# A change to a kernel

A Trainium2 kernel in Tile. Each change is traced through the code before it is run; then its result is given, and at the end why.

## The inputs

From the reference program:

~~~python
kernel_name = 'mk_perceiver_d1_seqx_r8_b6b185'
~~~

The reference program's inputs, by name, type and shape:

~~~text
x: float32 [16, 32, 512]
ctx_4096: float32 [16, 512, 512]
L0_xattn_W_lin1: float32 [64, 256]
L0_xattn_b_lin1: float32 [64]
L0_xattn_W_lin2: float32 [64, 256]
L0_xattn_b_lin2: float32 [64]
L0_xattn_W_conv1: float32 [32, 64]
L0_xattn_W_conv2: float32 [64, 64]
L0_xattn_W_conv3: float32 [32, 128]
L0_attn_norm_w: float32 [512]
L0_attn_in_proj_w: float32 [18560, 512]
L0_attn_conv_w: float32 [10240, 4]
L0_attn_conv_b: float32 [10240]
L0_attn_dt_bias: float32 [128]
L0_attn_A_log: float32 [128]
L0_attn_Dp: float32 [128]
L0_attn_gnorm_w: float32 [8192]
L0_attn_out_proj_w: float32 [512, 8192]
L0_ffn_w1q: float32 [1376, 128]
L0_ffn_a1: float32 [2, 512]
L0_ffn_b1: float32 [1376, 2]
L0_ffn_w3q: float32 [1376, 128]
L0_ffn_a3: float32 [2, 512]
L0_ffn_b3: float32 [1376, 2]
L0_ffn_w2q: float32 [512, 344]
L0_ffn_a2: float32 [2, 1376]
L0_ffn_b2: float32 [512, 2]
~~~

## The kernel

This version passes the check below. Parts that the changes do not touch are left out, as marked.

~~~python
from contextlib import ExitStack
import concourse.bass as bass
import concourse.tile as tile
from concourse import mybir
from concourse.masks import make_identity
from concourse._compat import with_exitstack
F32 = mybir.dt.float32
F16 = mybir.dt.float16
BF16 = mybir.dt.bfloat16
I32 = mybir.dt.int32
AF = mybir.ActivationFunctionType
ALU = mybir.AluOpType
AX = mybir.AxisListType
PSUM = bass.MemoryType.PSUM
DRAM = bass.MemoryType.DRAM
P = 128
B = 16
C = 32
D = 512
NBG = 4
M = 4
K = 10
NG = 12
NGRP = -(-D // NG)
NB = 3
QB = NB * K
NJ = NG // NB
NI = NJ * 4
CB = 3
CW = CB * NG * K
CN = CB * NG
BITS = 10
EPS = 1e-5
KR = 10
BIG = float(1 << 24)
SM = 1.0 / float(32.0 ** 0.5)
H_M, G_M, SEQ = 128, 8, 32
D_INNER = 8192
NT = D_INNER // P
TG = NT // G_M
HT = 86
NHT = 16
LR = 18
LEAD = 6
PREP = (49, 46, 42)
SPARE = 3
@with_exitstack
def kernel_body(ctx: ExitStack, tc: tile.TileContext, I, out):
    nc = tc.nc
    const = ctx.enter_context(tc.tile_pool(name="const", bufs=1))
    dram = ctx.enter_context(tc.tile_pool(name="dram", bufs=1, space=DRAM))
    id32 = const.tile([P, P], F32, name="id32")
    make_identity(nc, id32)
    ones = const.tile([P, P], F32, name="ones")
    nc.vector.memset(ones, 1.0)
    xt = const.tile([P, NBG, D], F32, name="xt")
    def rstd_steps(pool, dst, var, k, key):
        t = pool.tile([P, k], F32, tag="rs_t", name=f"rst_{key}")
        nc.vector.tensor_scalar(t, var, EPS, None, ALU.add)
        s = pool.tile([P, k], F32, tag="rs_s", name=f"rss_{key}")
        nc.scalar.activation(s, t, AF.Ln)
        r = pool.tile([P, k], F32, tag="rs_r", name=f"rsr_{key}")
        nc.scalar.activation(r, s, AF.Exp, scale=-0.5)
        yield
        h = pool.tile([P, k], F32, tag="rs_h", name=f"rsh_{key}")
# ... lines 66 to 69 left out
    def rstd(*args):
        for _ in rstd_steps(*args):
            pass
    def layernorm_steps(pool, dst, src, key):
        st = pool.tile([P, 6], F32, tag="ln_st", name=f"lnst_{key}")
        nc.vector.bn_stats(st, src)
        yield
        mv = pool.tile([P, 2], F32, tag="ln_mv", name=f"lnmv_{key}")
        nc.vector.bn_aggr(mv, st)
        r = pool.tile([P, 1], F32, tag="ln_r", name=f"lnr_{key}")
        yield from rstd_steps(pool, r, mv[:, 1:2], 1, key)
        nc.vector.tensor_scalar(dst, src, mv[:, 0:1], r, ALU.subtract, ALU.mult)
    def layernorm(*args):
        for _ in layernorm_steps(*args):
            pass
    U = const.tile([P, NBG, D], F32, name="U")
    def scan_input(pool, sq, q):
        u = U[:, q]
        yield from layernorm_steps(pool, u, xt[:, q], f"s{q}")
        nc.vector.tensor_tensor(xt[:, q], xt[:, q], u, ALU.add)
        ms = pool.tile([P, 1], F32, tag="ms", name=f"ms{q}")
        nc.scalar.activation(sq, u, AF.Square, accum_out=ms)
        yield
        nc.vector.tensor_scalar(ms, ms, 1.0 / D, None, ALU.mult)
        r = pool.tile([P, 1], F32, tag="msr", name=f"msr{q}")
        yield from rstd_steps(pool, r, ms, 1, f"ms{q}")
        nc.vector.tensor_scalar(u, u, r, None, ALU.mult)
        yield
# ... lines 98 to 100 left out
    late = ctx.enter_context(tc.tile_pool(name="late", bufs=1))
# ... lines 102 to 106 left out
class LowRank:
    def __init__(self, nc, tc, const, I):
        self.nc, self.tc, self.I = nc, tc, I
        self.weights = {
            n: const.tile([P, w], BF16, name=f"lb{n}") for n, w in (("1", HT * NHT), ("3", HT * NHT), ("2", D))
        }
        self.values = {n: const.tile([P, D], BF16, name=f"lv{n}") for n in ("1", "3", "2")}
        self.of = [const.tile([LR, 3], F32, name=f"lof{k}") for k in range(2)]
    def masks(self, pool):
        nc = self.nc
        t = pool.tile([LR, 3, 3], F32, name="lmask")
# ... lines 118 to 130 left out
    def split(self, pool, dst, src, of, key):
        nc = self.nc
        n = src.shape[-1]
        for k in range(3):
            p = pool.tile([LR, n], BF16, tag="lp", name=f"lp{key}_{k}")
            nc.vector.tensor_copy(p, src)
            if k < 2:
                nc.vector.tensor_tensor(src, src, p, ALU.subtract)
            if k == 0:
                nc.vector.tensor_scalar(dst, p, of[:, 0:1], None, ALU.mult)
            else:
                nc.vector.scalar_tensor_tensor(dst, p, of[:, k:k + 1], dst, ALU.mult, ALU.add)
    def load(self, pool, width=344):
# ... lines 144 to 147 left out
        for n, t in self.weights.items():
            for c in range(0, t.shape[-1], width):
                cols = slice(c, min(c + width, t.shape[-1]))
                w = pool.tile([LR, width], F32, tag="lw", name=f"lw{n}_{c}")[:, :cols.stop - c]
# ... lines 152 to 155 left out
def node_orders(nc, pool, tmp, ps, X, idx, id32, nid, own, others):
    NX = 3 * B
    N = 4 * B
    mn = pool.tile([NX, 1], F32, name="mn")
    nc.vector.tensor_reduce(mn, X, AX.X, ALU.min)
    mx = pool.tile([NX, 1], F32, name="mx")
    nc.vector.tensor_reduce(mx, X, AX.X, ALU.max)
    rng = pool.tile([NX, 1], F32, name="rng")
    nc.vector.tensor_tensor(rng, mx, mn, ALU.subtract)
    nc.vector.tensor_scalar(rng, rng, 1e-6, None, ALU.add)
    rc = pool.tile([NX, 1], F32, name="rc")
    nc.vector.reciprocal(rc, rng)
    nrng = pool.tile([NX, 1], F32, name="nrng")
    nc.vector.tensor_scalar(nrng, rng, -1.0, None, ALU.mult)
    q0 = pool.tile([NX, 1], F32, name="q0")
    nc.vector.tensor_scalar(q0, rc, float(2 ** BITS - 1), None, ALU.mult)
    top = pool.tile([NX, 1], F32, name="top")
    nc.vector.memset(top, float(2 ** BITS - 1))
    rem = pool.tile([NX, 1], F32, name="rem")
    nc.scalar.activation(rem, q0, AF.Identity, bias=top, scale=nrng)
    scale = pool.tile([NX, 1], F32, name="scale")
    nc.scalar.activation(scale, rem, AF.Identity, bias=q0, scale=rc)
    v = pool.tile([NX, D], F32, name="v")
    nc.vector.tensor_scalar(v, X, mn, scale, ALU.subtract, ALU.mult)
    vi = pool.tile([NX, D], I32, name="vi")
    nc.vector.tensor_copy(vi, v)
    vf = pool.tile([NX, D], F32, name="vf")
    nc.vector.tensor_copy(vf, vi)
    over = pool.tile([NX, D], F32, name="over")
# ... lines 185 to 187 left out
    pt = ps.tile([P, 4, NX], F32, tag="pt", name="pt", bufs=1)
    for c in range(4):
        nc.tensor.transpose(pt[:, c, :], vf[:, c * P:(c + 1) * P], id32[:NX, :NX])
    Q = pool.tile([P, 3, 4, B], I32, name="Q")
# ... lines 192 to 195 left out
    def new(key, n=2 * N):
        made.append(tmp.tile([P, n], I32, tag=key, name=f"{key}_{len(made)}"))
        return made[-1]
    def spread(dst, src):
        for s, mask in ((16, 0x030000FF), (8, 0x0300F00F), (4, 0x030C30C3), (2, 0x09249249)):
            sp = new("sp", 6 * N)[:, :src.shape[-1]]
            nc.vector.scalar_tensor_tensor(sp, src, s, src, ALU.logical_shift_left, ALU.bitwise_or)
            nc.vector.tensor_scalar(dst, sp, mask, None, ALU.bitwise_and)
            src = dst
    def parts(key, j):
        hi = pool.tile([P, 2 * N], I32, name=f"hi{j}")
        nc.vector.tensor_scalar(hi, key, 15, None, ALU.logical_shift_right)
        lo = pool.tile([P, 2 * N], I32, name=f"lo{j}")
# ... lines 209 to 211 left out
        for nm, src, scale in (("KH", hi, float(1 << 26)), ("KL", lo, 1.0)):
            t = pool.tile([P, 4, 2, B], F32, name=f"{nm}{j}")
# ... lines 214 to 219 left out
    def rows(keys, j, copy):
        R = 2 * B
        at = slice(R * j, R * j + R)
        made = []
        for nm, src in zip("hl", keys):
            pr = ps.tile([R, D], F32, tag="pr", name=f"pr{nm}{j}", bufs=2)
# ... lines 226 to 230 left out
            made.append((pr, pool.tile([R, 3, D], BF16, name=f"r{nm}{j}")))
# ... lines 232 to 244 left out
    S = pool.tile([P, 3, N], I32, name="S")
    spread(S.rearrange("p a n -> p (a n)"), q3.rearrange("p a n -> p (a n)"))
    key = pool.tile([P, 2, N], I32, name="key0")
# ... lines 248 to 255 left out
    for _ in rows(parts(key.rearrange("p j n -> p (j n)"), 0), 0, nc.scalar.copy):
        pass
    yield
    H = [pool.tile([P, 2, N], I32, name=f"H{i}") for i in range(3)]
# ... lines 260 to 264 left out
    def every_bit(i, k):
        m = new(f"m{i}")
        nc.vector.tensor_scalar(m, flat[i], 31 - k, 31, ALU.logical_shift_left, ALU.arith_shift_right)
        return m
    def below(i, w, k):
        nc.vector.scalar_tensor_tensor(flat[i], w, (1 << k) - 1, flat[i], ALU.bitwise_and, ALU.bitwise_xor)
    def both(key, a, b, op):
        t = new(key)
        nc.vector.tensor_tensor(t, a, b, op)
        return t
# ... lines 275 to 299 left out
    XX = pool.tile([P, 3, 2 * N], I32, name="XX")
# ... lines 301 to 306 left out
    key = pool.tile([P, 2 * N], I32, name="key1")
# ... lines 308 to 312 left out
def graph_part(nc, tc, cx, I, dram, id32, ones, xt, F0, layernorm_steps, rstd_steps, scan_input):
    cx.enter_context(tc.manual_schedule())
    gc = cx.enter_context(tc.tile_pool(name="gconst", bufs=1))
    keep = cx.enter_context(tc.tile_pool(name="gkeep", bufs=1))
    own = dram.tile([M * B, KR, D], BF16, name="own")
    others = dram.tile([M * B, KR, D], BF16, name="others")
    start = ExitStack()
    kp = start.enter_context(tc.tile_pool(name="keys", bufs=1))
    kt = start.enter_context(tc.tile_pool(name="keys_tmp", bufs=2))
    wp = start.enter_context(tc.tile_pool(name="wprep", bufs=1))
    kps = start.enter_context(tc.tile_pool(name="start_ps", bufs=1, space=PSUM))
    X = kp.tile([3 * B, D], F32, name="X")
    nc.sync.dma_start(out=X, in_=I["coords"])
    def load_x(g):
        nc.sync.dma_start(out=xt[:, g], in_=I["x"][g * P:(g + 1) * P])
    load_x(0)
    loaded = {}
    for L, co in ((1, 32), (2, 64)):
        for n, shape in (("wlA", [64, P]), ("wlC", [64, P]), ("wcT", [64, co]), ("bl", [64, 1])):
            t = wp.tile(shape, F32, name=f"{n}{L}")
            nc.sync.dma_start(out=t, in_=I[f"{n}{L}"])
            loaded[n, L] = t
    for dst, v, at in ((own, -1.0, (0, 4)), (others, 1.0, (2, 7))):
        t = kp.tile([M * B, D], BF16, name=f"sign{at[0]}")
# ... lines 337 to 339 left out
    idx = kp.tile([P, 2, 4, B], I32, name="idx")
    nc.gpsimd.iota(idx, pattern=[[0, 2], [P, 4], [0, B]], base=0, channel_multiplier=1)
    def zero(t):
        dims = " ".join("abcd"[:len(t.shape) - 1])
        nc.gpsimd.memset(t.rearrange(f"p {dims} -> p ({dims})").bitcast(F32), 0.0)
    layers = []
    for L, co in ((1, 32), (2, 64)):
        WA = [gc.tile([P, 4, 4, co], BF16, name=f"WA{L}_{k}") for k in range(3)]
        WC = gc.tile([P, co // 32, P], F32, name=f"WC{L}")
        for t in (*WA, WC):
            zero(t)
        layers.append((L, co, co // 32, WA, WC, gc.tile([P, 1], F32, name=f"HB{L}")))
    KS = []
    for k in range(2):
        kl = keep.tile([P, M, D], BF16, name=f"kl{k}")
        kr = keep.tile([P, D], BF16, name=f"kr{k}")
# ... lines 356 to 358 left out
    DD = [keep.tile([P, 4, CW + 8], F16, name=f"DD{k}") for k in range(3)]
    DX = [keep.tile([P, 4, 4, CW], F16, name=f"DX{k}") for k in range(3)]
    EN = [keep.tile([P, NI, 32], F32, name=f"EN{k}") for k in range(2)]
    rank = keep.tile([P, 4, M, B], F32, name="rank")
    F1 = [keep.tile([P, D], F32, name=f"F1_{g}") for g in range(NBG)]
    W3 = gc.tile([P, 4, P], F32, name="W3")
# ... lines 365 to 370 left out
    it2 = gc.tile([P, D], F16, name="it2")
    nc.gpsimd.iota(it2, pattern=[[2, D]], base=-(D - 1), channel_multiplier=0, allow_small_or_imprecise_dtypes=True)
    NQ = NG * K
    mL = gc.tile([P, 4, 32], BF16, name="mL")
    mR = gc.tile([P, NI * QB], BF16, name="mR")
# ... lines 376 to 380 left out
        t4 = t.rearrange("p i (n k) -> p i n k", k=K)
# ... lines 382 to 392 left out
    idb = gc.tile([P, P], BF16, name="idb")
    nc.scalar.copy(idb, id32)
    nid = kp.tile([P, P], BF16, name="nid")
    nc.scalar.mul(nid, id32, -1.0)
    orders = node_orders(nc, kp, kt, kps, X, idx, id32, nid, own, others)
    def weights(L, co, npair, WA, WC, HB):
        wa, wc, wt, bl = (loaded[n, L] for n in ("wlA", "wlC", "wcT", "bl"))
        pw = kps.tile([P, 4, co], F32, tag="w", name=f"pw{L}", bufs=2)
# ... lines 401 to 406 left out
        pc = kps.tile([P, co], F32, tag="w", name=f"pc{L}", bufs=2)
# ... lines 408 to 428 left out
        wt4 = wp.tile([64, P], F32, name=f"wtr{L}")
# ... lines 430 to 432 left out
        pb = kps.tile([P, 1], F32, tag="w", name=f"pb{L}", bufs=2)
        nc.tensor.matmul(pb, lhsT=wt4, rhs=bl, start=True, stop=True)
        nc.scalar.copy(HB, pb)
    sgn = keep.tile([P, D], BF16, name="sgn")
    def load_keys(b, methods):
        kl, kr = KS[b % 2]
        for m in methods:
            nc.sync.dma_start(out=kr[32 * m:32 * m + KR], in_=others[m * B + b])
            nc.sync.dma_start(out=kl[32 * m:32 * m + KR, m], in_=own[m * B + b])
    def compare(t, b, c, m):
        kl, kr = KS[b % 2]
        nc.tensor.matmul(t, lhsT=kl[:, m, c * P:(c + 1) * P], rhs=kr, start=True, stop=True)
        nc.scalar.activation(sgn, t, AF.Sign, accum_out=rank[:, c, m, b:b + 1])
    ranked = [0]
    HALF = 8
    FIRST = 8 * HALF
    def ranks_of(b):
        return FIRST // 2 + HALF * (b + 1) if b < 4 else 4 * M * (b + 1)
# ... lines 451 to 472 left out
    for _ in first:
# ... lines 474 to 477 left out
    for _ in second:
        pass
    next(orders)
    def first_tile(n):
        return kps.tile([P, D], F32, tag="kd", name=f"kd{n}", bufs=3)
    for n in range(3 * HALF):
        rank_step(first_tile)
    for _ in orders:
        for _ in range(2):
# ... lines 487 to 490 left out
    id30 = gc.tile([P, QB], F32, name="id30")
# ... lines 492 to 494 left out
    smc = gc.tile([P, 1], F32, name="smc")
# ... lines 496 to 498 left out
    big = cx.enter_context(tc.tile_pool(name="gbig", bufs=1))
    wk = cx.enter_context(tc.tile_pool(name="gwk", bufs=2))
    sm = cx.enter_context(tc.tile_pool(name="gsm", bufs=3))
    ps_s = cx.enter_context(tc.tile_pool(name="gps_s", bufs=2, space=PSUM))
    ps_2 = cx.enter_context(tc.tile_pool(name="gps_2", bufs=2, space=PSUM))
    ps_1 = cx.enter_context(tc.tile_pool(name="gps_1", bufs=1, space=PSUM))
    def early_tile(n):
        if n % 2:
            return ps_s.tile([P, 512], F32, tag="s", name=f"kd{n}")
        return later_tile(n)
    def later_tile(n):
        return ps_1.tile([P, D], F32, tag="misc", bufs=2, name=f"kd{n}")
    KEPT = ()
    kept = {}
    transfers = []
    def prep(g, layer, early=False):
# ... lines 515 to 520 left out
        dC = dram.tile([P, D], F32, name=f"dC{key}")
        nc.sync.dma_start(out=dC, in_=src)
        pf = ps_1.tile([P, 4, P], F32, tag="misc", bufs=2, name=f"pf{key}")
        for c in range(4):
            nc.tensor.transpose(pf[:, c], src[:, c * P:(c + 1) * P], id32)
        FT = wk.tile([P, 4, P], F32, tag="FT", name=f"FT{key}", bufs=1)
        nc.scalar.copy(FT, pf)
        yield
        F3 = [wk.tile([P, 4, P], BF16, tag=f"F3_{k}", name=f"F3_{k}{key}", bufs=1) for k in range(3)]
# ... lines 530 to 535 left out
        def share():
            c16 = wk.tile([P, D], F16, tag="c16", name=f"c16{key}", bufs=1)
            nc.vector.tensor_copy(c16, src)
            yield
            c32 = wk.tile([P, D], F32, tag="c32", name=f"c32{key}", bufs=1)
# ... lines 541 to 543 left out
            hc = wk.tile([P, npair, D], F32, tag="hc", name=f"hc{key}")
            for pr in range(npair):
                ph = ps_1.tile([P, D], F32, tag="misc", bufs=2, name=f"ph{key}_{pr}")
# ... lines 547 to 553 left out
        crep = big.tile([P, 4, D], F32, tag="crep", name=f"crep{key}", bufs=2)
        later = []
        def centre(b):
            for m in range(M):
                r = 32 * b + 8 * m
                nc.sync.dma_start(
                    out=crep[r:r + 8], in_=dC[32 * b:32 * b + 32].rearrange("(h c) n -> c h n", h=4)
                )
# ... lines 562 to 564 left out
        def tick():
            for t in list(later):
                t[0] -= 1
                if t[0] <= 0:
                    later.remove(t)
                    t[1]()
        yield
        fs = big.tile([P, 4, D + 4], F32, tag="fs", name=f"fs{key}", bufs=2)
        pend = []
        def place():
# ... lines 575 to 583 left out
            so = wk.tile([P, D], F32, tag="so", name=f"so{key}_{b}", bufs=2)
            nc.scalar.copy(so, pp)
            dS = dram.tile([P, D], F32, name=f"dS{key}_{b}")
            def store():
                nc.sync.dma_start(out=dS, in_=so)
                if not early:
                    centre(b)
                later.append([3, spread])
            def spread():
                for m in range(M):
                    r = 32 * b + 8 * m
                    nc.sync.dma_start(
                        out=fs[r:r + 8, :, :D], in_=dS[32 * m:32 * m + 32].rearrange("(h c) n -> c h n", h=4)
                    )
            later.append([2, store])
        for b in range(4):
            while ranked[0] < ranks_of(4 * g + b):
                yield False
            pp = None
            for c in range(4):
                if c == 0:
                    pp = ps_1.tile([P, D], F32, tag="pp", name=f"pp{key}_{b}")
                if at_hand and len(pend) == 2:
                    place()
                    tick()
                    yield
                ohs = [
                    wk.tile([P, 2, D], BF16, tag="oh", name=f"oh{key}_{b}_{c}_{i}", bufs=4) for i in range(2)
                ]
                for i, oh in enumerate(ohs):
                    if at_hand:
                        transfers.append((oh, kept[g, b, c, i]))
                        continue
                    for j in range(2):
                        m = 2 * i + j
                        nc.vector.tensor_scalar(
                            oh[:, j], it2, rank[:, c, m, 4 * g + b:4 * g + b + 1], None, ALU.is_equal
                        )
                    if layer == 0 and g in KEPT:
                        kept[g, b, c, i] = dram.tile([P, 2, D], BF16, name=f"k{key}_{b}_{c}_{i}")
                        def keep_it(to=kept[g, b, c, i], oh=oh):
                            nc.scalar.dma_start(out=to, in_=oh)
                        later.append([1, keep_it])
                    if i == 0:
                        tick()
                        yield
                if pend and not at_hand:
                    place()
                pend.append((b, c, ohs, pp))
                tick()
                yield
# ... lines 635 to 647 left out
    def differences(at, gi):
        fs, crep, _ = made[keys[at]]
        slot, c0 = at_piece(at, gi)
# ... lines 651 to 653 left out
        n1 = min(first + NG, D)
        half = K // 2
        if first == 0:
            for n in range(half):
                k = n + half + 1
                cen = crep[:, :, n:n + 1]
                nc.gpsimd.tensor_tensor(
                    d[:, :, n - n0, :k], fs[:, :, :k], cen.to_broadcast([P, 4, k]), ALU.subtract
                )
                if k < K:
                    nc.gpsimd.tensor_tensor(
                        d[:, :, n - n0, k:], fs[:, :, k - 1:k].to_broadcast([P, 4, K - k]),
                        cen.to_broadcast([P, 4, K - k]), ALU.subtract,
                    )
        m0 = max(first, half)
        a = fs[:, :, m0 - half:n1 - half]
        win = bass.AP(a.tensor, a.offset, [*a.ap, (1, K)])
        nc.gpsimd.tensor_tensor(
            d[:, :, m0 - n0:n1 - n0], win,
            crep[:, :, m0:n1].unsqueeze(3).to_broadcast([P, 4, n1 - m0, K]), ALU.subtract,
        )
        begun = at * NGRP + gi
        if c0 == (CB - 1) * NQ or begun in (0, len(order) * NGRP - 1):
            cols = slice(NQ * (begun == CB - 1), NQ if begun == 0 else CW)
            for b in range(4):
                rb = slice(32 * b, 32 * b + 32)
                nc.sync.dma_start(out=DX[slot][rb, :, b, cols], in_=DD[slot][rb, :, cols])
    tails = []
    live = {}
    state = {}
    def begin(at):
        g, layer = order[at]
        L, co, npair, WA, WC, HB = layers[layer]
        key = keys[at]
        per = 4 // npair
        nst = -(-NGRP // per)
        mxo = wk.tile([P, npair, D], F32, tag="mxo", name=f"mxo{key}")
        stats = wk.tile([P, npair, nst, 6], F32, tag="stats", name=f"stats{key}")
        state[at] = key, co, npair, WA, made[key][2], per, mxo, stats
    def at_piece(at, gi):
        p, r = divmod(at * NGRP + gi, CB)
        return p % 3, r * NQ
    def scores(at, gi):
        slot, c1 = at_piece(at, gi)
        d, dx = DD[slot], DX[slot]
        s = ps_s.tile([P, 512], F32, tag="s", name=f"s{at}_{gi}")[:, :NI * QB]
        nc.tensor.matmul(
            s, lhsT=mL.rearrange("p i q -> p (i q)"), rhs=mR, start=True, stop=False, skip_group_check=True
        )
        for j in range(NJ):
            c0 = c1 + j * QB
            for h in range(4):
                rh = slice(32 * h, 32 * h + 32)
                nc.tensor.matmul(
                    s[rh, j * 4 * QB:(j + 1) * 4 * QB].rearrange("p (b q) -> p b q", b=4),
                    lhsT=d[:, h, c0:c0 + 32], rhs=dx[:, h, :, c0:c0 + QB],
                    start=False, stop=(j == NJ - 1), skip_group_check=True,
                )
        live["s", at, gi] = s
    def greatest(at, gi):
        c = sm.tile([P, NI], BF16, tag="c", name=f"c{at}_{gi}")
        nc.vector.tensor_reduce(
            c, live["s", at, gi].rearrange("p (i q) -> p i q", q=QB), AX.X, ALU.max, negate=True
        )
        live["c", at, gi] = c
    def expo(at, gi):
        s, c = live.pop(("s", at, gi)), live.pop(("c", at, gi))
        nc.tensor.matmul(
            s, lhsT=idb, rhs=c.unsqueeze(2).to_broadcast([P, NI, QB]), start=False, stop=True,
            skip_group_check=True,
        )
        e = sm.tile([P, NI, QB], F32, tag="e1", name=f"e1{at}_{gi}", bufs=3)
        nc.scalar.activation(e, s.rearrange("p (i q) -> p i q", q=QB), AF.Exp, scale=smc)
        live["e1", at, gi] = e
    def sums(at, gi):
        e = live.pop(("e1", at, gi))
        z = sm.tile([P, NI], F32, tag="z", name=f"z{at}_{gi}")
        nc.vector.tensor_reduce(z, e, AX.X, ALU.add)
        live["z", at, gi] = e, z
    def shares(at, gi):
        e, z = live.pop(("z", at, gi))
        rz = sm.tile([P, NI], F32, tag="rz", name=f"rz{at}_{gi}")
        nc.vector.reciprocal(rz, z)
        en = EN[(at * NGRP + gi) % 2]
        nc.gpsimd.tensor_tensor(en[:, :, :QB], e, rz.unsqueeze(2).to_broadcast([P, NI, QB]), ALU.mult)
    def turn(at, gi):
        e = sm.tile([P, NI, 32], F32, tag="e2", name=f"e2{at}_{gi}", bufs=2)
        en = EN[(at * NGRP + gi) % 2]
        nc.vector.transpose(e.rearrange("p i q -> p (i q)"), en.rearrange("p i q -> p (i q)"))
        live["e2", at, gi] = e
    def mapped(at, gi):
        key, co, npair, WA = state[at][:4]
        slot, c1 = at_piece(at, gi)
        d = DD[slot]
        us = sm.tile([P, NJ, 4 * co], F32, tag="us", name=f"us{at}_{gi}", bufs=4)
        u = None
        nj = NJ // npair
        for j in range(NJ):
            c0 = c1 + j * QB
            jj = j % nj
            if jj == 0:
                u = ps_2.tile([P, nj, 4 * co], F32, tag="u", name=f"u{at}_{gi}_{j}")
            for k in range(3):
                for h in range(4):
                    rh = slice(32 * h, 32 * h + 32)
                    nc.tensor.matmul(
                        u[rh, jj], lhsT=d[:, h, c0:c0 + 32], rhs=WA[k][:, h].rearrange("p b o -> p (b o)"),
                        start=(jj == 0 and k == 0), stop=(k == 2), skip_group_check=True,
                    )
            if jj == nj - 1:
                nc.scalar.copy(us[:, j - jj:j + 1], u)
        live["us", at, gi] = us
    def outputs(at, gi):
        key, co, npair, WA, hc, per = state[at][:6]
        us, e = live.pop(("us", at, gi)), live.pop(("e2", at, gi))
        slot = gi % per
        if slot == 0:
            live["h", at] = ps_1.tile([P, npair, per * NQ], F32, tag="h", name=f"h{at}_{gi}")
            if npair == 1:
                f0 = gi * NG
                nn = min(f0 + per * NG, D) - f0
                nc.tensor.matmul(
                    live["h", at][:, 0, :nn * K].rearrange("p (n j) -> p n j", j=K), lhsT=id32,
                    rhs=hc[:, 0, f0:f0 + nn].unsqueeze(2).to_broadcast([P, nn, K]), start=True, stop=False,
                    skip_group_check=True,
                )
        h = live["h", at]
        for j in range(NJ):
            for b in range(4):
                pr, r = divmod(b * co, P)
                q0 = slot * NQ + j * QB
                nc.tensor.matmul(
                    h[r:r + co, pr, q0:q0 + QB], lhsT=us[:, j, b * co:(b + 1) * co],
                    rhs=e[:, 4 * j + b, :QB], start=npair > 1, stop=True, skip_group_check=True,
                )
        if slot == per - 1 or gi == NGRP - 1:
            live["full", at, gi] = h
    def reduce(at, gi):
        key, co, npair, WA, hc, per, mxo, stats = state[at]
        h = live.pop(("full", at, gi), None)
        if h is None:
            return
        f0 = (gi - gi % per) * NG
        nn = min((gi + 1) * NG, D) - f0
        hs = h[:, :, :nn * K].rearrange("p r (n j) -> p r n j", j=K)
        if layers[order[at][1]][0] == 2:
            t = sm.tile([P, npair, per * NG, K], F32, tag="hs", name=f"hs{at}_{gi}", bufs=1)
            nc.vector.tensor_tensor(
                t[:, :, :nn], hs, hc[:, :, f0:f0 + nn].unsqueeze(3).to_broadcast([P, npair, nn, K]), ALU.add,
            )
            hs = t[:, :, :nn]
        def greatest_of():
            nc.vector.tensor_reduce(mxo[:, :, f0:f0 + nn], hs, AX.X, ALU.max)
        def moments(pr):
            nc.vector.bn_stats(stats[:, pr, gi // per], hs[:, pr].rearrange("p n j -> p (n j)"))
        if npair == 1:
            greatest_of()
            moments(0)
        else:
            moments(0)
            live["rest", at] = lambda: (greatest_of(), moments(1))
        if gi == NGRP - 1:
            rest(at, gi)
            tails.append(end(at))
    def rest(at, gi):
        if ("rest", at) in live:
            live.pop(("rest", at))()
    def end(at):
# ... lines 822 to 824 left out
        for pr in range(npair):
            mv = sm.tile([P, 2], F32, tag="mv", name=f"mv{key}_{pr}")
            nc.vector.bn_aggr(mv, stats[:, pr].rearrange("p k s -> p (k s)"))
            r = sm.tile([P, 1], F32, tag="hr", name=f"hr{key}_{pr}")
            yield from rstd_steps(sm, r, mv[:, 1:2], 1, f"h{key}_{pr}")
            dst = F1[g] if layer == 0 else wk.tile([P, D], F32, tag=f"F2_{pr}", name=f"F2_{key}_{pr}", bufs=1)
            yield from lrelu_norm(dst, mxo[:, pr], mv[:, 0:1], r, f"{key}_{pr}")
            res.append(dst)
        if layer == 1:
            yield from finish(g, res)
    def lrelu_norm(dst, src, mean, r, key):
        t = wk.tile([P, D], F32, tag="lr", name=f"lr{key}", bufs=1)
        nc.vector.tensor_scalar(t, src, mean, r, ALU.subtract, ALU.mult)
        yield
        nc.vector.scalar_tensor_tensor(dst, t, 0.2, t, ALU.mult, ALU.max)
        yield
    def junk(q):
        return wk.tile([P, D], F32, tag="h3", name=f"usq{q}", bufs=1)
    def finish(g, F2):
        p3 = ps_1.tile([P, D], F32, tag="misc", bufs=2, name=f"p3_{g}")
        for j, f in enumerate((F0[:, g], F1[g], *F2)):
            nc.tensor.matmul(p3, lhsT=W3[:, j], rhs=f, start=(j == 0), stop=(j == 3))
        h3 = wk.tile([P, D], F32, tag="h3", name=f"h3_{g}", bufs=1)
        nc.scalar.copy(h3, p3)
        yield
        n3 = wk.tile([P, D], F32, tag="n3", name=f"n3_{g}", bufs=1)
        yield from layernorm_steps(sm, n3, h3, f"f{g}")
        yield
        nc.vector.scalar_tensor_tensor(n3, n3, 0.2, n3, ALU.mult, ALU.max)
        yield
        nc.vector.tensor_tensor(xt[:, g], xt[:, g], n3, ALU.add)
    made = {}
    order = [(0, 0), (1, 0), (0, 1), (2, 0), (1, 1), (3, 0), (2, 1), (3, 1)]
    keys = [f"{layers[layer][0]}_{g}" for g, layer in order]
    first = prep(*order[0], early=True)
    for _ in range(4):
        next(first)
    for _ in first:
        if ranked[0] < FIRST:
# ... lines 864 to 870 left out
    def at_hand(at):
        g, layer = order[at]
        return layer == 1 and g in KEPT
    def steps(at, gi):
        if tails:
            if next(tails[0], tails) is tails:
                tails.pop(0)
            if at + 1 >= len(order) or not at_hand(at + 1):
                return
        if at + 1 >= len(order):
            return
        if at + 1 not in ahead:
            if at > 0 and gi < 4 and not at_hand(at + 1):
                return
            g, layer = order[at + 1]
            ahead[at + 1] = [prep(g, layer), PREP[layer + at_hand(at + 1)]]
        a = ahead[at + 1]
        for _ in range(2 if a[1] > NGRP - LEAD - SPARE - gi else 1):
            if next(a[0], None) is False:
                break
            a[1] -= 1
    def wanted(at):
        return ranks_of(4 * min(NBG, 1 + sum(layer == 0 for _, layer in order[:at + 1])) - 1)
    ahead = {}
    blocks = [(at, gi) for at in range(len(order)) for gi in range(NGRP)]
    for it in range(len(blocks) + 5):
        def do(step, lag):
            if 0 <= it - lag < len(blocks):
                step(*blocks[it - lag])
        at, gi = blocks[it] if it < len(blocks) else (len(order), 0)
        if gi == 0 and it < len(blocks):
            begin(at)
        do(expo, 1)
        for oh, of in transfers:
# ... lines 905 to 913 left out
        do(mapped, 0)
        do(sums, 1)
        if at + 1 == len(order) and gi == 4:
            tails.extend(scan_input(sm, junk(q), q) for q in range(NBG - 1))
        steps(at, gi)
        do(shares, 1)
        if ranked[0] < wanted(at) and (at == 0 or gi % 2):
            rank_step(later_tile)
        do(outputs, 3)
        if at == 0 and gi < 8:
            rank_step(later_tile)
        if it + LEAD < len(blocks):
# ... lines 926 to 929 left out
            differences(to, g2)
    for t in (*tails, scan_input(sm, junk(NBG - 1), NBG - 1)):
        for _ in t:
            pass
def scan_part(nc, tc, cx, I, id32, ones, xt, u, rstd, lows):
    sc = cx.enter_context(tc.tile_pool(name="sconst", bufs=1))
    wk = cx.enter_context(tc.tile_pool(name="swk", bufs=2))
    sm = cx.enter_context(tc.tile_pool(name="ssm", bufs=3))
    wpool = cx.enter_context(tc.tile_pool(name="sw", bufs=4))
    ps_p = cx.enter_context(tc.tile_pool(name="sps_p", bufs=2, space=PSUM))
    ps_m = cx.enter_context(tc.tile_pool(name="sps_m", bufs=2, space=PSUM))
    ps_y = cx.enter_context(tc.tile_pool(name="sps_y", bufs=2, space=PSUM))
    ps_o = cx.enter_context(tc.tile_pool(name="sps_o", bufs=2, space=PSUM))
    def load(name, shape):
        t = sc.tile(shape, F32, name=f"t_{name}")
        nc.sync.dma_start(out=t, in_=I[name])
        return t
    nw = load("norm_w", [P, 4])
    cw = load("conv_w", [P, 80, 4])
# ... lines 949 to 951 left out
    def bcast(name):
        t = sc.tile([P, H_M], F32, name=f"t_{name}")
        nc.sync.dma_start(out=t, in_=I[name].partition_broadcast(P))
        return t
    dtb = bcast("dt_bias")
    al = bcast("A_log")
    le = sc.tile([P, P], F32, name="le")
    gt = sc.tile([P, P], F32, name="gt")
    for t, base, cmul, op, b2, c2, s2 in ((le, 0, -1, ALU.is_ge, 0, 1, -32), (gt, 0, 1, ALU.is_gt, 31, -1, 32)):
        nc.gpsimd.memset(t, 1.0)
        nc.gpsimd.affine_select(
            out=t, in_=t, compare_op=op, fill=0.0, base=base, pattern=[[-cmul, P]], channel_multiplier=cmul
        )
        nc.gpsimd.affine_select(
            out=t, in_=t, compare_op=ALU.is_ge, fill=0.0, base=b2, pattern=[[s2, 4], [0, 32]], channel_multiplier=c2
        )
    lei = sc.tile([P, SEQ], F32, name="lei")
    nc.vector.tensor_tensor(lei, le[:, :SEQ], le[:, SEQ:2 * SEQ], ALU.add)
    for b in (2, 3):
        nc.vector.tensor_tensor(lei, lei, le[:, b * SEQ:(b + 1) * SEQ], ALU.add)
    hT = sc.tile([P, 4, D], F32, name="hT")
    for q in range(4):
        pt = ps_m.tile([P, 4, P], F32, tag="m", name=f"pt{q}")
# ... lines 975 to 979 left out
    def project(t, tag):
        w = wpool.tile([P, 4, P], F32, tag="win", name=f"win{tag}", bufs=6)
        nc.sync.dma_start(out=w, in_=I["in_proj"][t])
        pp = ps_p.tile([P, D], F32, tag="p", name=f"pp{tag}")
        for k in range(4):
            nc.tensor.matmul(pp, lhsT=w[:, k], rhs=hT[:, k], start=(k == 0), stop=(k == 3))
        return pp
    def convolve_steps(dst, t, tag):
        pp = project(NT + t, f"c{tag}")
        y = wk.tile([P, B, SEQ], F32, tag="cy", name=f"cy{tag}", bufs=3)
# ... lines 990 to 994 left out
        for sh in (1, 2, 3):
            nc.vector.scalar_tensor_tensor(
                y[:, :, sh:], pv[:, :, :SEQ - sh], cw[:, t, 3 - sh:4 - sh], y[:, :, sh:], ALU.mult, ALU.add
            )
        nc.scalar.activation(dst, y.rearrange("p b s -> p (b s)"), AF.Silu)
    def convolve(*args):
        for _ in convolve_steps(*args):
            pass
    wdt = wpool.tile([P, 4, P], F32, tag="win", name="wdt", bufs=6)
    nc.sync.dma_start(out=wdt, in_=I["in_proj"][2 * NT + 16])
    pd = ps_m.tile([P, 4, H_M], F32, tag="m", name="pd")
# ... lines 1006 to 1010 left out
    dt = sc.tile([P, 4, H_M], F32, name="dt")
    dA = sc.tile([P, 4, H_M], F32, name="dA")
    with tc.tile_pool(name="soft", bufs=1) as sp:
        xd = sp.tile([P, 4, H_M], F32, name="xd")
        nc.vector.tensor_tensor(xd, pd, dtb.unsqueeze(1).to_broadcast([P, 4, H_M]), ALU.add)
        ab = sp.tile([P, 4, H_M], F32, name="ab")
        nc.scalar.activation(ab, xd, AF.Abs)
        e = sp.tile([P, 4, H_M], F32, name="e")
        nc.scalar.activation(e, ab, AF.Exp, scale=-1.0)
        s = sp.tile([P, 4, H_M], F32, name="s")
        nc.vector.tensor_scalar(s, e, 2.0, None, ALU.add)
        nc.vector.reciprocal(s, s)
        nc.vector.tensor_tensor(s, s, e, ALU.mult)
        s2 = sp.tile([P, 4, H_M], F32, name="s2")
        nc.vector.tensor_tensor(s2, s, s, ALU.mult)
        acc = sp.tile([P, 4, H_M], F32, name="acc")
        nc.vector.tensor_scalar(acc, s2, 2.0 / 17.0, None, ALU.mult)
        for n in range(15, 2, -2):
            nc.vector.scalar_tensor_tensor(acc, acc, 2.0 / n, s2, ALU.add, ALU.mult)
        nc.vector.scalar_tensor_tensor(acc, acc, 2.0, s, ALU.add, ALU.mult)
        nc.vector.scalar_tensor_tensor(dt, xd, 0.0, acc, ALU.max, ALU.add)
        ea = sp.tile([P, H_M], F32, name="ea")
        nc.scalar.activation(ea, al, AF.Exp)
# ... lines 1034 to 1036 left out
    CB = sc.tile([P, G_M, 4, P], F32, name="CB")
    with tc.tile_pool(name="bc", bufs=2) as bp:
        for g in range(G_M):
            Bg = bp.tile([P, D], F32, tag="Bg", name=f"Bg{g}")
            convolve(Bg, NT + g, f"B{g}")
            Cg = bp.tile([P, D], F32, tag="Cg", name=f"Cg{g}")
            convolve(Cg, NT + G_M + g, f"C{g}")
            pc = ps_m.tile([P, 4, P], F32, tag="m", name=f"pcb{g}")
            for q in range(4):
                tq = slice(q * P, (q + 1) * P)
                nc.tensor.matmul(pc[:, q], lhsT=Bg[:, tq], rhs=Cg[:, tq], start=True, stop=True)
            nc.vector.tensor_tensor(CB[:, g], pc, le.unsqueeze(1).to_broadcast([P, 4, P]), ALU.mult)
    low = cx.enter_context(tc.tile_pool(name="low", bufs=2))
    parts = lows.load(low)
    big = cx.enter_context(tc.tile_pool(name="sbig", bufs=2))
    cx.enter_context(tc.manual_schedule())
    made = {}
    def gate(g, i):
        if i == 0:
            made[g] = [big.tile([P, TG, D], F32, tag=n, name=f"{n}{g}") for n in ("gs", "hid")]
        pg = project(g * TG + i, f"g{g * TG + i}")
        nc.scalar.activation(made[g][0][:, i], pg, AF.Silu)
    def current(g, i):
        t = g * TG + i
        yield from convolve_steps(made[g][1][:, i], t, f"h{t}")
        if g > 0:
            next(parts, None)
    def decays(h):
        da = sm.tile([P, 4, 4, SEQ], F32, tag="da", name=f"da{h}", bufs=2)
        nc.gpsimd.tensor_tensor(
            da, lei.unsqueeze(1).unsqueeze(1).to_broadcast([P, 4, 4, SEQ]),
            dA[:, :, h:h + 4].rearrange("p q h -> p h q").unsqueeze(3).to_broadcast([P, 4, 4, SEQ]), ALU.mult,
        )
        pl = ps_m.tile([P, 4, 4, SEQ], F32, tag="m", name=f"pl{h}")
        nc.tensor.matmul(
            pl.rearrange("p h q i -> p (h q i)"), lhsT=gt, rhs=da.rearrange("p h q i -> p (h q i)"),
            start=True, stop=True,
        )
        ed = sm.tile([P, 4, 4, SEQ], F32, tag="ed", name=f"ed{h}", bufs=2)
        nc.scalar.activation(ed, pl, AF.Exp)
        return ed
    decay = {}
    def ahead(h):
        if h < H_M:
            decay[h] = decays(h)
    class Mix:
        def __init__(self, g):
            self.g = g
            self.gs, self.hid = made.pop(g)
            self.ssq = wk.tile([P, D], F32, tag="ssq", name=f"ssq{g}")
            self.wo = []
            self.pairs = []
            self.sums = None
        def turn(self, i):
            t = self.g * TG + i
            pt = ps_m.tile([P, 4, P], F32, tag="m", name=f"pht{t}")
            for q in range(4):
# ... lines 1094 to 1096 left out
            hd = sm.tile([P, 4, 2, 64], F32, tag="hd", name=f"hd{t}", bufs=2)
# ... lines 1098 to 1101 left out
            els = []
            h0 = 4 * (t // 2)
            for j in range(2):
                el = sm.tile([P, 4, P], F32, tag="el", name=f"el{2 * t + j}", bufs=3)
                nc.vector.tensor_tensor(
                    el.rearrange("p q (b i) -> p q b i", b=4),
                    decay[h0][:, 2 * (i % 2) + j].unsqueeze(2).to_broadcast([P, 4, 4, SEQ]),
                    CB[:, self.g].rearrange("p q (b i) -> p q b i", b=4), ALU.mult,
                )
                els.append(el)
            if i % 2:
                decay.pop(h0)
            self.now = hd, els
            w = wpool.tile([P, D], F32, tag="wo", name=f"wo{t}", bufs=TG + 2)
            nc.sync.dma_start(out=w, in_=I["out_proj"][t])
            self.wo.append(w)
        def outputs(self, i):
            t = self.g * TG + i
            hd, els = self.now
            py = ps_y.tile([P, 4, P], F32, tag="y", name=f"py{t}")
            for q in range(4):
                for j in range(2):
                    nc.tensor.matmul(
                        py[64 * j:64 * j + 64, q], lhsT=hd[:, q, j], rhs=els[j][:, q], start=True, stop=True
                    )
            self.py = py
        def gated(self, i):
            t = self.g * TG + i
            gs, hid, ssq = self.gs, self.hid, self.ssq
            pyf = self.py.rearrange("p q t -> p (q t)")
            nc.vector.scalar_tensor_tensor(hid[:, i], hid[:, i], dpc[:, t:t + 1], pyf, ALU.mult, ALU.add)
            nc.vector.tensor_tensor(gs[:, i], gs[:, i], hid[:, i], ALU.mult)
            if i == 0:
                nc.scalar.activation(ssq, gs[:, i], AF.Square)
            else:
                sq = wk.tile([P, D], F32, tag="sq", name=f"sq{t}")
                nc.scalar.activation(sq, gs[:, i], AF.Square)
                nc.gpsimd.tensor_tensor(ssq, ssq, sq, ALU.add)
            nc.scalar.activation(gs[:, i], gs[:, i], AF.Copy, scale=gnw[:, t:t + 1])
        def closing(self):
            return close(self.g, self.gs, self.ssq, self.wo, self.pairs)
    def root(g, ssq):
        pn = ps_y.tile([P, 4], F32, tag="y", name=f"pn{g}")
        for q in range(4):
            nc.tensor.matmul(pn[:, q:q + 1], lhsT=ssq[:, q * P:(q + 1) * P], rhs=ones[:, 0:1], start=True, stop=True)
        mean = sm.tile([P, 4], F32, tag="gm", name=f"gm{g}")
        nc.vector.tensor_scalar(mean, pn, 1.0 / (TG * P), None, ALU.mult)
        rs = sm.tile([P, 4], F32, tag="gr", name=f"gr{g}")
        rstd(sm, rs, mean, 4, f"gn{g}")
        return rs
    def close(g, gs, ssq, wo, pairs):
        for q in range(4):
            po = ps_o.tile([P, D], F32, tag="o", name=f"po{g}_{q}")
            for i in range(TG):
                nc.tensor.matmul(
                    po, lhsT=gs[:, i, q * P:(q + 1) * P], rhs=wo[i], start=(i == 0), stop=(i == TG - 1)
                )
                if i == TG // 2 - 1:
                    yield
            if q == 0:
                rs = root(g, ssq)
            nc.vector.scalar_tensor_tensor(xt[:, q], po, rs[:, q:q + 1], xt[:, q], ALU.mult, ALU.add)
            yield
    def end_of(c):
        for _ in c or ():
            pass
    for i in range(TG):
        gate(0, i)
        end_of(current(0, i))
    ahead(0)
    last = None
    for g in range(G_M):
        mix = Mix(g)
        conv = None
        for i in range(TG):
            if g + 1 < G_M:
                gate(g + 1, i)
            end_of(conv)
            conv = None
            if i:
                mix.gated(i - 1)
            mix.turn(i)
            if g + 1 < G_M:
                conv = current(g + 1, i)
                next(conv)
            else:
                next(last, None)
            mix.outputs(i)
        end_of(conv)
        mix.gated(TG - 1)
        end_of(last)
        last = mix.closing()
        if g + 2 != G_M:
            end_of(last)
            last = None
def ffn_part(nc, tc, cx, I, id32, xt, layernorm, lows, out):
    fc = cx.enter_context(tc.tile_pool(name="fconst", bufs=1))
    wk = cx.enter_context(tc.tile_pool(name="fwk", bufs=2))
    sm = cx.enter_context(tc.tile_pool(name="fsm", bufs=3))
    ps = cx.enter_context(tc.tile_pool(name="fps", bufs=2, space=PSUM))
    ps1 = cx.enter_context(tc.tile_pool(name="fps1", bufs=1, space=PSUM))
    NH = HT * NHT
# ... lines 1204 to 1207 left out
    ):
        w[name] = fc.tile(shape, F32, name=f"f_{name}")
        nc.sync.dma_start(out=w[name], in_=I[name])
        if name[0] == "a":
            t = fc.tile([shape[0], shape[1], LR], F32, name=f"f_{name}r")
# ... lines 1213 to 1217 left out
    v = fc.tile([P, 4, D], F32, name="v")
    for q in range(4):
        layernorm(sm, v[:, q], xt[:, q], f"ff{q}")
    vT = fc.tile([P, 4, D], F32, name="vT")
    for k in range(4):
        pt = ps.tile([P, 4, P], F32, tag="t", name=f"fpt{k}")
        for q in range(4):
            nc.tensor.transpose(pt[:, q], v[:, q, k * P:(k + 1) * P], id32)
        nc.scalar.copy(vT[:, k], pt.rearrange("p q t -> p (q t)"))
    vs = fc.tile([P, D], F32, name="vs")
    nc.vector.tensor_tensor(vs, vT[:, 0], vT[:, 1], ALU.add)
    for k in (2, 3):
        nc.vector.tensor_tensor(vs, vs, vT[:, k], ALU.add)
    def lower(n, pa):
        t = fc.tile([LR, D], F32, name=f"low{n}")
        nc.vector.tensor_scalar(t, pa, 0.5, None, ALU.mult)
        lows.split(wk, lows.values[n][:LR], t, lows.of[0], f"v{n}")
    for n in ("1", "3"):
        pa = ps1.tile([LR, D], F32, tag="lo", name=f"pa{n}")
# ... lines 1237 to 1239 left out
    gsum = fc.tile([HT, 4, D], F32, name="gsum")
    pa2 = ps1.tile([LR, D], F32, tag="lo2", name="pa2")
    half = []
    def first(t):
        pp = {}
        for n in ("1", "3"):
            pp[n] = ps.tile([HT, D], F32, tag=f"p{n}", name=f"fp{n}_{t}")
            nc.tensor.matmul(pp[n], lhsT=w[f"w{n}T"][:, t * HT:(t + 1) * HT], rhs=vs, start=True, stop=False)
        half.append(pp)
    first(0)
    for t in range(NHT):
        if t + 1 < NHT:
            first(t + 1)
        pp = half.pop(0)
        for n in ("1", "3"):
            nc.tensor.matmul(
                pp[n], lhsT=lows.weights[n][:, t * HT:(t + 1) * HT], rhs=lows.values[n], start=False, stop=True
            )
        sg = wk.tile([HT, D], F32, tag="sg", name=f"sg{t}")
        nc.scalar.activation(sg, pp["1"], AF.Silu)
        r = t % 4
        gt = gsum[:, r] if t < 4 else wk.tile([HT, D], F32, tag="gt", name=f"gt{t}")
        nc.vector.tensor_tensor(gt, sg, pp["3"], ALU.mult)
        nc.tensor.matmul(pa2, lhsT=w["a2T"][:, t], rhs=gt, start=(t == 0), stop=(t == NHT - 1))
        if t >= 4:
            nc.vector.tensor_tensor(gsum[:, r], gsum[:, r], gt, ALU.add)
    lower("2", pa2)
    for q in range(4):
        tq = slice(q * P, (q + 1) * P)
        po = ps.tile([P, D], F32, tag="t", name=f"fpo{q}")
        for r in range(4):
            nc.tensor.matmul(po, lhsT=gsum[:, r, tq], rhs=w["w2T"][:, r], start=(r == 0), stop=False)
        nc.tensor.matmul(po, lhsT=lows.values["2"][:, tq], rhs=lows.weights["2"], start=False, stop=True)
        o = wk.tile([P, D], F32, tag="fo", name=f"fo{q}")
        nc.vector.tensor_tensor(o, po, xt[:, q], ALU.add)
        nc.sync.dma_start(out=out[tq, :], in_=o)
def _layouts(x, ctx_4096, **w):
# ... lines 1277 to 1282 left out
        at = [perm.index(m) for m in range(M)]
# ... lines 1284 to 1304 left out
    a["b2T"] = w["ffn_b2"].T
    return {k: np.ascontiguousarray(v) for k, v in a.items()}
def kernel(**inputs):
    import concourse.bacc as bacc
# ... lines 1309 to 1311 left out
    aps = {
        k: nc.dram_tensor(f"in_{k}", v.shape, mybir.dt.from_np(v.dtype), kind="ExternalInput").ap()
        for k, v in arrays.items()
    }
    out = nc.dram_tensor("out", (B * C, D), F32, kind="ExternalOutput").ap()
    with tile.TileContext(nc) as tc:
        kernel_body(tc, aps, out)
    r = run_bass_kernel_spmd(nc, [{f"in_{k}": v for k, v in arrays.items()}], core_ids=[0])
    return r.results[0]["out"].reshape(B, C, D)
~~~

## The check

Each version is built for the chip and then run in the instruction-level simulator with its race detector on. The run must end, and the outputs must be finite and agree with the reference within bounds. A version can fail by a data race, a semaphore race, a deadlock, NaN or inf, wrong values, a read of memory that it has not written, or a refusal by the build. The simulator fills memory that was never written with NaN and refuses most reads of bytes that still belong to an earlier tile. Tile gives a tile its slot at its first write; tiles of one tag take their slots in the order in which the code first writes them, while other ready work may be reordered; a deadlock over slots is found when the kernel is built.

## Change 1, to the kernel above

~~~diff
--- before.py
+++ after.py
@@ -1062,7 +1062,7 @@
         if g > 0:
             next(parts, None)
     def decays(h):
-        da = sm.tile([P, 4, 4, SEQ], F32, tag="da", name=f"da{h}", bufs=2)
+        da = sm.tile([P, 4, 4, SEQ], F32, tag="da", name=f"da{h}", bufs=1)
         nc.gpsimd.tensor_tensor(
             da, lei.unsqueeze(1).unsqueeze(1).to_broadcast([P, 4, 4, SEQ]),
             dA[:, :, h:h + 4].rearrange("p q h -> p h q").unsqueeze(3).to_broadcast([P, 4, 4, SEQ]), ALU.mult,
@@ -1102,7 +1102,7 @@
             els = []
             h0 = 4 * (t // 2)
             for j in range(2):
-                el = sm.tile([P, 4, P], F32, tag="el", name=f"el{2 * t + j}", bufs=3)
+                el = sm.tile([P, 4, P], F32, tag="el", name=f"el{2 * t + j}", bufs=2)
                 nc.vector.tensor_tensor(
                     el.rearrange("p q (b i) -> p q b i", b=4),
                     decay[h0][:, 2 * (i % 2) + j].unsqueeze(2).to_broadcast([P, 4, 4, SEQ]),
@@ -1112,7 +1112,7 @@
             if i % 2:
                 decay.pop(h0)
             self.now = hd, els
-            w = wpool.tile([P, D], F32, tag="wo", name=f"wo{t}", bufs=TG + 2)
+            w = wpool.tile([P, D], F32, tag="wo", name=f"wo{t}", bufs=TG)
             nc.sync.dma_start(out=w, in_=I["out_proj"][t])
             self.wo.append(w)
         def outputs(self, i):
@@ -1138,6 +1138,14 @@
                 nc.scalar.activation(sq, gs[:, i], AF.Square)
                 nc.gpsimd.tensor_tensor(ssq, ssq, sq, ALU.add)
             nc.scalar.activation(gs[:, i], gs[:, i], AF.Copy, scale=gnw[:, t:t + 1])
+        def summed(self, i):
+            if self.sums is None and i % 2 == 0 and i:
+                self.sums = operands(self.g, i // 2 - 1, self.gs, self.wo)
+            if self.sums:
+                got = next(self.sums)
+                if got:
+                    self.pairs.append(got)
+                    self.sums = None
         def closing(self):
             return close(self.g, self.gs, self.ssq, self.wo, self.pairs)
     def root(g, ssq):
@@ -1149,19 +1157,63 @@
         rs = sm.tile([P, 4], F32, tag="gr", name=f"gr{g}")
         rstd(sm, rs, mean, 4, f"gn{g}")
         return rs
+    HN = D // 2
+    def tokens(gs, i, r):
+        return gs[:, i].rearrange("p (a r t) -> p r a t", a=2, r=2)[:, r]
+    def operands(g, p, gs, wo):
+        i0, i1 = 2 * p, 2 * p + 1
+        a11, a21, a12, a22 = (tokens(gs, i, r) for i in (i0, i1) for r in (0, 1))
+        S = sm.tile([P, 3, 2, P], F32, tag="osum", name=f"osum{g}_{p}", bufs=TG // 2)
+        s1, s2, s4 = (S[:, k] for k in range(3))
+        b11, b12, b21, b22 = (w[:, k * HN:(k + 1) * HN] for w in (wo[i0], wo[i1]) for k in (0, 1))
+        T = sm.tile([P, 3, HN], F32, tag="wsum", name=f"wsum{g}_{p}", bufs=TG // 2)
+        t1, t2, t4 = (T[:, k] for k in range(3))
+        nc.vector.tensor_tensor(t1, b12, b11, ALU.subtract)
+        nc.vector.tensor_tensor(t2, b22, t1, ALU.subtract)
+        nc.vector.tensor_tensor(b12, b22, b12, ALU.subtract)
+        nc.vector.tensor_tensor(t4, b21, t2, ALU.subtract)
+        yield
+        nc.vector.tensor_tensor(s1, a21, a22, ALU.add)
+        nc.vector.tensor_tensor(s2, s1, a11, ALU.subtract)
+        nc.vector.tensor_tensor(a21, a11, a21, ALU.subtract)
+        nc.vector.tensor_tensor(s4, a12, s2, ALU.subtract)
+        yield [(a11, b11), (a12, b21), (s4, b22), (a22, t4), (s1, t1), (s2, t2), (a21, b12)]
     def close(g, gs, ssq, wo, pairs):
-        for q in range(4):
-            po = ps_o.tile([P, D], F32, tag="o", name=f"po{g}_{q}")
-            for i in range(TG):
-                nc.tensor.matmul(
-                    po, lhsT=gs[:, i, q * P:(q + 1) * P], rhs=wo[i], start=(i == 0), stop=(i == TG - 1)
-                )
-                if i == TG // 2 - 1:
-                    yield
-            if q == 0:
+        acc = []
+        for h in range(2):
+            banks = [
+                pool.tile([P, 2, HN], F32, tag=tag, name=f"po{g}_{h}_{tag}{k}")
+                for pool, tag in (((ps_p, "p"), (ps_m, "m")), ((ps_o, "o"), (ps_y, "y")))[h if g + 1 < G_M else 1]
+                for k in range(2)
+            ]
+            acc = [banks[k // 2][:, k % 2] for k in range(7)]
+            for p, products in enumerate(pairs):
+                for k, (x, y) in enumerate(products):
+                    nc.tensor.matmul(
+                        acc[k], lhsT=x[:, h], rhs=y, start=(p == 0 and k % 2 == 0), stop=(p == TG // 2 - 1),
+                        skip_group_check=True,
+                    )
+                yield
+            if h == 0:
                 rs = root(g, ssq)
-            nc.vector.scalar_tensor_tensor(xt[:, q], po, rs[:, q:q + 1], xt[:, q], ALU.mult, ALU.add)
-            yield
+            p1, p2, p3, p4, p5, p6, p7 = acc
+            t0, t1 = (wk.tile([P, D], F32, tag="sq", name=f"ou{g}_{h}_{k}") for k in range(2))
+            u2, u3, c = t0[:, :HN], t0[:, HN:], t1[:, :HN]
+            def add_to(q, half, v):
+                x = xt[:, 2 * h + q, half * HN:(half + 1) * HN]
+                nc.vector.scalar_tensor_tensor(x, v, rs[:, 2 * h + q:2 * h + q + 1], x, ALU.mult, ALU.add)
+            nc.scalar.copy(c, p1)
+            nc.vector.tensor_tensor(u2, c, p6, ALU.add)
+            nc.vector.tensor_tensor(c, c, p2, ALU.add)
+            add_to(0, 0, c)
+            nc.vector.tensor_tensor(u3, u2, p7, ALU.add)
+            nc.vector.tensor_tensor(u2, u2, p5, ALU.add)
+            nc.vector.tensor_tensor(u2, u2, p3, ALU.add)
+            add_to(0, 1, u2)
+            nc.vector.tensor_tensor(c, u3, p4, ALU.add)
+            add_to(1, 0, c)
+            nc.vector.tensor_tensor(u3, u3, p5, ALU.add)
+            add_to(1, 1, u3)
     def end_of(c):
         for _ in c or ():
             pass
@@ -1186,9 +1238,12 @@
                 next(conv)
             else:
                 next(last, None)
+            mix.summed(i)
             mix.outputs(i)
         end_of(conv)
         mix.gated(TG - 1)
+        for _ in range(2):
+            mix.summed(TG)
         end_of(last)
         last = mix.closing()
         if g + 2 != G_M:
~~~

### Trace

1. The diff, hunk by hunk.
 - `decays`: SBUF tag `da` goes from 2 slots to 1.
 - `turn`: tag `el` goes from 3 slots to 2, and tag `wo` from `TG + 2` = 10 to `TG` = 8.
 - `Mix.summed`: new; it drives `operands` and fills `self.pairs`.
 - `operands`: new tags `osum` and `wsum`, `TG // 2` = 4 slots each; it rewrites parts of `gs` and `wo` in place.
 - `close`: seven [P, 256] accumulators in four banks from tags `p`, `m`, `o`, `y`; scratch comes from tag `sq`.
 - Main loop: `summed(i)` before `outputs(i)`, and two calls of `summed(TG)` after `gated(TG - 1)`.

2. Is the algebra right? s1=a21+a22, s2=s1-a11, s3=a11-a21 (stored in a21), s4=a12-s2. t1=b12-b11, t2=b22-t1, t3=b22-b12 (stored in b12), t4=b21-t2. The outputs are c11=p1+p2, c12=p1+p6+p5+p3, c21=p1+p6+p7+p4 and c22=p1+p6+p7+p5. The sign of t4 is flipped and p4 is added, so they agree with the block product. b12 is overwritten after t1 has read it, and a21 after s1.

3. Are the indices right? `tokens` maps token a·256+r·128+t, so `x[:, h]` with row block r is q=2h+r. `add_to` uses `xt[:, 2 * h + q]`, the same index. Each operand is [P,128] by [P,256] and the output is [P,256]. This closes.

4. Which trips build the pairs? At i=2 `gated(1)` has run, and `summed(2)` starts pair 0; i=3 appends it. i=4,5 give pair 1 and i=6,7 pair 2. After `gated(7)`, the two calls with 8 start and append pair 3. There are four pairs, so `p == TG // 2 - 1` is reached.

5. Do two groups in one bank destroy each other? For k=0, p=0, `start` clears the bank's bits. For k=1, p=0 there is no start, so its columns have clear bits and are overwritten. The Trainium skill's PSUM page allows this idiom on disjoint columns. The same holds for k=2/3 and 4/5; k=6 starts alone. A bank is 2·256·4 = 2048 bytes. VectorE reads at most one PSUM operand in each addition. This closes.

6. Space, from printed tiles in bytes per partition. The cuts are da 2048, el 2048 and wo 4096, or 8192. The additions are 4·3072 twice, or 24576. Net growth is 16384.
 - const about 27008 (id32, ones, xt, U, low-rank tiles)
 - sconst about 32400
 - `sbig` 65536
 - `sw` 12288+16384 = 28672
 - `swk` 14336
 - `ssm` about 39200
 - printed `low` tiles 2·1376+2·688 = 4128

 The sum is about 211280 against roughly 212992. It fits on the printed lines, but parts of `load` and of `late` are left out, so refusal for space stays possible and unproved.

7. Do the accumulators obtain banks for g=0..5? The line `[h if g + 1 < G_M else 1]` gives p,p,m,m for h=0 and o,o,y,y for h=1. `end_of(last)` runs the generator at once, with no other allocation between its yields. `root` takes a `y` slot at h=0 while the accumulators hold p and m. Earlier `py` tiles have been consumed by `gated`. This closes for these groups.

8. What about g=6? `if g + 2 != G_M` is false, since 8 == 8, so `last` is carried into the loop of g=7. There `next(last, None)` runs once per i, after `turn(i)`. As 6+1 < 8, h=0 uses `p` and `m`. At i=0 the pair-0 matmuls write four banks and take both `m` slots. The pair-1, 2 and 3 matmuls come at i=1, 2 and 3, and the readers at i=4. At i=1 `mix.turn(1)` comes first, with `pt = ps_m.tile([P, 4, P], F32, tag="m", ...)`, a third `m` tile. The transpose lines are left out, but `pt` needs a slot when it is first written.

9. Can the third `m` tile be served? A slot frees only after the last reader of `po6_0_m0` or `po6_0_m1`. Those readers follow the pair-3 matmuls, which stand behind `turn(1)` on TensorE. `tc.manual_schedule()` is entered before this loop, which by its name keeps the written order. TensorE then waits for a slot whose release needs later TensorE instructions. This is a cycle.

10. Is there another hold in the same region? `wo` has 8 slots, all held by group 6 when g=7 begins. `wo56` can land only after close(6) reads one of its `wo` tiles for the last time, in h=1, p=0, which is issued at i=4. But `summed(2)` for g=7 reads `b12, b11` of `wo56` on VectorE at i=2. The `el` writes of i=3 stand behind it, and `outputs(3)` on TensorE needs them before the matmuls of i=4. This is a second cycle. The four `wsum` slots, all held by group 6, give the same one. The old code had two spare `wo` slots and no such early VectorE read.

11. Group 7's own close: index 1 gives o,o,y,y already at h=0, and `root` then asks for `pn` in tag `y`. Both `y` slots hold p5/p6 and p7, read after `root` in written order. The VectorE read of `pn` stands before those reads, so this is a third cycle. If VectorE and ScalarE work were reordered, p7's bank could free early, so this one depends on the kept order.

12. `da` with one slot: the next `tensor_tensor` waits for the previous `pl` matmul, issued earlier; no cycle. `el` with two: both are read by `outputs(i)` before `turn(i + 1)`. `sq` with two slots: t0 and t1 fit, and the previous holders were read earlier. These close.

13. Weighing: the arithmetic, pairing and bank flags hold. The deferred close of group 6 holds both `m` slots, all `wo` slots and all sum slots across yields where group 7 needs them, and in the kept order this cannot resolve. The forecast is a deadlock over slots, found at build. The smaller alternatives are a space refusal, or a pass if the scheduler may move work past these waits.

Verdict before the run: it deadlocks (chance of passing: 12 in 100).

### Result

The version deadlocked.

~~~text
DeadlockException: Deadlock detected!
Tile wo56_45127 (needed by I-45128, InstDMACopy from kernel.py::1116) is waiting for a slot of tag 'wo' of pool 'sw' (bufs=8); all of that tag's slots are held by wo48_44680, wo49_44733, wo50_44782, wo51_44843, wo52_44896, wo53_44957, wo54_45010, wo55_45071.
Tile pht57_45153 (needed by I-45154, InstMatmult from kernel.py::1094) is waiting for a slot of tag 'm' of pool 'sps_m' (bufs=2); all of that tag's slots are held by po6_0_m0_45131, po6_0_m1_45132.
If the tiles on a line above must be live at the same time, raise bufs= for their tag or give some of them another tag.
  line 1372, in kernel: with tile.TileContext(nc) as tc:
~~~

## Trying a fix

Steps 8 to 10 found both reported waits: `wo56` behind `wo48` to `wo55`, and `pht57` behind `po6_0_m0` and `po6_0_m1`. Closing group 6 before group 7 frees both; spare slots would exceed step 6's space. Step 11's `pn` wait, still hidden, needs `p` and `m` banks.

~~~diff
--- before.py
+++ after.py
@@ -1184,5 +1184,5 @@
             banks = [
                 pool.tile([P, 2, HN], F32, tag=tag, name=f"po{g}_{h}_{tag}{k}")
-                for pool, tag in (((ps_p, "p"), (ps_m, "m")), ((ps_o, "o"), (ps_y, "y")))[h if g + 1 < G_M else 1]
+                for pool, tag in (((ps_p, "p"), (ps_m, "m")), ((ps_o, "o"), (ps_y, "y")))[h]
                 for k in range(2)
             ]
@@ -1247,7 +1247,5 @@
         end_of(last)
         last = mix.closing()
-        if g + 2 != G_M:
-            end_of(last)
-            last = None
+        end_of(last)
 def ffn_part(nc, tc, cx, I, id32, xt, layernorm, lows, out):
     fc = cx.enter_context(tc.tile_pool(name="fconst", bufs=1))
~~~

Every close now runs to its end before the next `turn`, so group 6 holds no `wo`, `m`, `osum` or `wsum` slot that group 7 awaits. Index `[h]` leaves tag `y` to `pn` at h=0. The exhausted generator keeps `next(last, None)` legal where None would raise. No space is added. The remaining risk is a value or race fault that the deadlock kept from running; the traced algebra and bank flags make a pass likely. Chance of passing: 88 in 100.

The patched version passed the check.

The run confirms that with both hunks the build orders every instruction and the check passes; the patched version was not run on a chip. It cures both waits and keeps the seven products in all eight groups. It gives up the overlap of group 6's close with group 7's loop. The `[h]` hunk was not tested alone. A carried close could be mended at its banks and at the `wo`, `osum` and `wsum` counts, but the space objection rests on step 6's partial sum.

## Why change 1 failed

The deciding rule is in the message: a tile waits while all of its tag's slots are held. Only group 6's close was carried into the next group's loop. Before the change that was harmless: `close` accumulated in tag `o` only, which group 7's loop does not use, and `wo` had two spare slots with no reader before close(7). That the written order is kept under `manual_schedule` is likely, not printed.

On a chip. The build stops while the instructions are being ordered, so no program exists and nothing reaches a chip.

The trace in hindsight. The forecast was right. Steps 8 and 9 decided it, and the `wo` half of step 10 also holds. The byte sums, 16384 of growth and about 211280 in all, recount. Step 9 rested on a guess, that `tc.manual_schedule()` "by its name keeps the written order", and step 8 on left-out transpose lines; the message confirms that the transpose waits. Step 6's doubt is settled by the patched version, which keeps these pools and slot counts and fits. Step 10's early VectorE read of `wo56` and its remark on the sum slots are not separately shown; the patched version ends close(6) before either arises. Step 11's third cycle was not run either, since the patched version gives `pn` a free `y` slot by taking `p` and `m` at h=0.

To carry over. When a generator is changed to hold slots of a shared tag, in PSUM or SBUF, across its yields, find each caller that interleaves it and check whether the interleaved code needs more slots of that tag than are left before the generator's last reader.
